# A change to a kernel

A Trainium2 kernel in raw Bass. Each change is traced through the code before it is run; then its result is given, and at the end why.

## The inputs

The reference program's inputs, by name, type and shape:

~~~text
x: float32 [16, 128, 256]
ctx_2048: float32 [16, 128, 256]
mask_BxS2_if1: int32 [16, 128]
L0_attn_W_to_kv: float32 [64, 256]
L0_attn_W_compress: float32 [32, 64]
L0_attn_ln_gamma: float32 [32]
L0_attn_ln_beta: float32 [32]
L0_attn_W_q_comp: float32 [32, 32]
L0_attn_W_kv_comp: float32 [64, 32]
L0_attn_W_comp2lat: float32 [64, 32]
L0_attn_W_out_res: float32 [256, 64]
L0_attn_b_out_res: float32 [256]
L0_xattn_w_q: float32 [256, 256]
L0_xattn_w_k: float32 [64, 256]
L0_xattn_w_v: float32 [64, 256]
L0_xattn_w_o: float32 [256, 256]
L0_xattn_b_o: float32 [256]
L0_ffn_gate_weight: float32 [32, 256]
L0_ffn_gate_up_proj: float32 [32, 192, 256]
L0_ffn_down_proj: float32 [32, 256, 96]
~~~

## The kernel

This version passes the check below. Parts that the changes do not touch are left out, as marked.

~~~python
import itertools
import concourse.bass as bass
from concourse import mybir
from contextlib import ExitStack
NB, P, D = 16, 128, 256
KC = D // P
NE, NI, TOP = 32, 96, 8
SENT = 7
NG, HG, HD = 8, 4, 8
GD = NG * HD
# ... lines 11 to 16 stand in the diff
H = 64
VW = 66
NTOK = NB * P
SLOTS = NTOK // P
NFULL = NTOK * SENT // P
NBLK = NFULL + NE
# ... lines 23 to 30 left out
PITCH = 304
NRING = 5
PADS_ACT = {q: (q - 1,) for q in range(1, 11)}
PADS_SP = {4: (10, 11), **{q: (q + 7,) for q in range(5, 25)}}
DONE = [(max(NA + NE, SENT * (last + 1) + NE) + 1) // 2 for last in EPOCH]
FETCH = {**{44 + 2 * b: b for b in range(6)}, **{57 + 2 * b: 6 + b for b in range(5)}, **{67 + 2 * b: 11 + b for b in range(3)}}
LATE = (2, 4)
# ... lines 38 to 58 stand in the diff
           "sc3": 82.6, "sc4": 84.5, "sc5": 86.4, "sc6": 87.7},
# ... lines 60 to 72 stand in the diff
    with ExitStack() as ctx:
        def sb(name, shape, dt=f32):
            return ctx.enter_context(nc.sbuf_tensor(name, shape, dt))
        def two(name, shape, dt=f32):
            return [sb(f"{name}_{p}", shape, dt) for p in range(2)]
        scalars, used = sb("scalars", [P, 64]), iter(range(64))
        def one():
# ... lines 80 to 86 left out
        con = sb("con", [P, C1])
        ident = con[:, 0:P]
        causal, causalT = con[:, P:2 * P], con[:, 2 * P:3 * P]
        at0 = 3 * P
        cos = con[:, at0:at0 + 2 * DC]
# ... lines 92 to 98 stand in the diff
        iota_e, at0 = cob[:, at0:at0 + NE], at0 + NE
        iota_i, at0 = cob[:, at0:at0 + NFULL], at0 + NFULL
        iota_s, at0 = cob[:, at0:at0 + SLOTS], at0 + SLOTS
        diag, at0 = cob[:, at0:at0 + NE], at0 + NE
# ... lines 103 to 109 stand in the diff
        gb_sb, bo_sb = sb("gb_sb", [DC, 2]), sb("bo_sb", [P, D])
        wq_sb, wo_sb, wkv_sb = sb("wq_sb", [P, KC, D]), sb("wo_sb", [P, KC, D]), sb("wkv_sb", [P, KC, 2 * GD])
        pool_a = sb("pool_a", [P, 18 * D])
        xin, x1, xn, xnT, x1n, x1nT, o_nat, oT2, xTs = ([pool_a[:, (2 * n + p) * D:(2 * n + p + 1) * D] for p in range(2)] for n in range(9))
        l_tokv, l_outres = xTs[0][0:DL, :], xTs[1][0:DL, :]
# ... lines 115 to 122 stand in the diff
        veps = {n: [one(), one()] for n in LN}
        rstd = {n: [one(), one()] for n in LN}
        chat, chT = two("chat", [P, DC]), two("chT", [P, P])
        rope_c, rope_s, qk = (two(n, [P, 2 * DC]) for n in ("rope_c", "rope_s", "qk"))
        v_sb, qkT = two("v_sb", [P, VW]), two("qkT", [P, 2, P])
        nmax, den, rden = ([one(), one()] for _ in range(3))
# ... lines 129 to 136 stand in the diff
        va_g = [v[:, 0:NG * (HD + 1)].rearrange("p (g d) -> p g d", g=NG) for v in va]
        NM = sb("NM", [P, HG, P])
# ... lines 139 to 145 stand in the diff
        nlmax = [one(), one()]
        ev, mr1, mr2 = two("ev", [P, NE + TOP]), sb("mr1", [P, NE + TOP]), sb("mr2", [P, NE + TOP])
        e8, e7, kept, out8, e8k = (sb(n, [P, TOP]) for n in ("e8", "e7", "kept", "out8", "e8k"))
        tot, rtot, ksum, rk = (one() for _ in range(4))
        cum = [sb(f"cum{n}", [P, 2 * TOP]) for n in range(4)]
# ... lines 151 to 162 left out
        pad = sb("pad", [P, PITCH])
        pause = sb("pause", [P, 320])
# ... lines 165 to 176 left out
        NFIN = 5
        fin = [pool_a[:, 18 * D - SENT * D:]] + [u[:, 0:SENT * D].bitcast(f32) for u in (KA_all, Q2_all)] + [spent[:, n * SENT * D:(n + 1) * SENT * D] for n in range(2)]
        total = [wo_sb[:, 0, :], wo_sb[:, 1, :]] + [VC[:, n, 2:4, :].rearrange("p h n -> p (h n)") for n in range(2)]
        two_rows = NM[:, :, :].rearrange("p h n -> p (h n)")
        def place(b):
            return b % 3 if b < NB - 2 else 3 + b - (NB - 2)
        bank = [ctx.enter_context(nc.psum_tensor(f"bank{n}", [P, 512], f32)) for n in range(8)]
        R_PS, V_PS, RING = bank[0:2], bank[2], bank[3:8]
# ... lines 185 to 195 stand in the diff
                 "XT xtc gu th av bv hT hts Y yc w k dst fsum fadd").split()
# ... lines 197 to 203 stand in the diff
        def landed(b, n=1):
            return 16 * n * (b // 2 + 1)
        def pads(eng, experts):
            for n in experts:
                row = eng.value_load(tbl_i[0:1, 2 * NBLK + n:2 * NBLK + n + 1], min_val=0, max_val=NE * REG * P - P)
                eng.dma_start(rows[bass.ds(row, P), :], pad[:, :]).then_inc(S["padded"], 16)
        def stored(eng, q):
            eng.wait_ge(S["pr"][q % FEED], 32 * (q // FEED + 1))
# ... lines 212 to 216 left out
        def _(sp):
            def small(name, *loads):
                for dst, src in loads:
                    sp.dma_start(dst, src).then_inc(S[name], 16)
            def ldx(b):
                if b >= 2:
                    sp.wait_ge(S["x1"], nth("x1", b - 2))
                if b != 1:
                    sp.dma_start(xin[b % 2][:, :], x[b]).then_inc(S["x_in"][b % 2], 16)
                if b == 0:
                    small("w_first", (con[:, :], con1))
                    small("w_small", (l_outres, woutresT), (l_c2l, wc2l), (gb_sb[:, :], gb))
                    sp.wait_ge(S["zw"], 2)
                    small("w_small", (wqkv_sb[0:DC, :], wqkv), (wback[DC:DC + 1, :], bout))
            def ldc(b):
                if b >= 2:
                    sp.wait_ge(S["kv"], nth("kv", b - 2))
                sp.dma_start(ctx_sb[b % 2][:, :, :], ctxT[b]).then_inc(S["ctx_in"][b % 2], 16)
# ... lines 235 to 244 stand in the diff
            def w(n):
                def f(_):
                    if n < 8:
                        k, e = n // 4, n % 4 * 8
                        small("wgu", (wgu_sb[:, k, e:e + 8, :], wgu[:, k, e:e + 8, :]))
# ... lines 250 to 253 left out
            def n3(b):
                if b == 1:
                    sp.wait_ge(S["pad"], 2)
                    sp.dma_start(rows[NE * REG * P:, :], pad[:, :]).then_inc(S["dummy"], 16)
            def store(b):
                sp.wait_ge(S["fadd"], nth("fadd", b))
                sp.dma_start(out[b], total[b % 4]).then_inc(S["out"][b % 4], 16)
            schedule("SP", {"ldx": ldx, "ldc": ldc, "n3": n3, **{f"w{n}": w(n) for n in range(10)}})
            sp.wait_ge(S["lists"], 1)
# ... lines 263 to 267 left out
            for q in range(NPAIR):
# ... lines 269 to 278 left out
                for j in range(2):
                    at = NBLK + 2 * q + j
# ... lines 281 to 291 left out
            for n in range(4):
                sp.wait_ge(S["out"][n], 16 * NB // 4)
        @block.gpsimd
        def _(pool):
            gp = nc.gpsimd
            gp.memset(pad[:, :], 0.0).then_inc(S["pad"], 1)
            gp.memset(wqkv_sb[:, :], 0.0).then_inc(S["zw"], 1)
            gp.memset(wback[:, :], 0.0).then_inc(S["zw"], 1)
            gp.memset(half[:, :], -0.5).then_inc(S["setup_g"], 1)
            gp.memset(eps[:, :], EPS).then_inc(S["setup_g"], 1)
            for p in range(2):
                gp.memset(chT[p][:, :], 0.0).then_inc(S["setup_g"], 1)
                gp.memset(v_sb[p][:, DC:], 1.0).then_inc(S["setup_g"], 1)
# ... lines 305 to 311 stand in the diff
            pool.wait_ge(S["ve"], 1)
            gp.tensor_tensor(rstd["ln1"][0][:, :], veps["ln1"][0][:, :], half[:, :], ALU.pow).then_inc(S["rs1"], 1)
            for p in range(2):
                gp.memset(va[p][:, NG * (HD + 1):], 0.0).then_inc(S["setup_g"], 1)
                gp.memset(vaL[p][:, :], 0.0).then_inc(S["vl"], 1)
                pool.wait_ge(S["vl"], 3 * p + 1)
                for u in range(2):
                    gp.memset(vaL[p][u * H:u * H + H, :].rearrange("p (n c) -> p n c", c=H)[:, :, 32 * u + HD:32 * u + HD + 1], 1.0).then_inc(S["vl"], 1)
                    pool.wait_ge(S["vl"], 3 * p + 2 + u)
                gp.memset(va_g[p][:, :, HD:HD + 1], 1.0).then_inc(S["setup_g"], 1)
                gp.memset(ev[p][:, NE:], -5.0).then_inc(S["setup_g"], 1)
                gp.memset(rowb[p][:, ROW:], 0.0).then_inc(S["setup_g"], 1)
            gp.memset(e7[:, SENT:], -5.0).then_inc(S["setup_g"], 1)
            gp.memset(stack[:, 0:NE], 0.0).then_inc(S["setup_g"], 1)
            for c in cum:
                gp.memset(c[:, 0:TOP], 0.0).then_inc(S["setup_g"], 1)
            gp.memset(ones[:, :], 1.0).then_inc(S["setup_g"], 1)
            gp.memset(ones16[:, :], 1.0).then_inc(S["setup_g"], 1)
            gp.memset(Msum[1][:, :], 0.0).then_inc(S["setup_g"], 1)
            steps_done = itertools.count(2)
            def inv_std(ln, sm, sr, b):
                pool.wait_ge(S[sm], nth(sm, b))
                gp.tensor_tensor(veps[ln][b % 2][:, :], mv[ln][b % 2][:, 1:2], eps[:, :], ALU.add).then_inc(S["ve"], 1)
                pool.wait_ge(S["ve"], next(steps_done))
                gp.tensor_tensor(rstd[ln][b % 2][:, :], veps[ln][b % 2][:, :], half[:, :], ALU.pow).then_inc(S[sr], 1)
            def r1(b):
                if b > 0:
                    inv_std("ln1", "mv1", "rs1", b)
            def r4(b):
                inv_std("lnc", "mvc", "rsc", b)
            def r7(b):
                pool.wait_ge(S["rc"], nth("rc", b))
                pool.wait_ge(S["rsn"], nth("rsn", b))
                gp.tensor_tensor(qk[b % 2][:, :], rope_c[b % 2][:, :], rope_s[b % 2][:, :], ALU.add).then_inc(S["qk"], 1)
            def r13(b):
# ... lines 347 to 357 stand in the diff
                pool.wait_ge(S["x1"], nth("x1", b))
                gp.tensor_tensor(x2[:, b, :], x1[b % 2][:, :], bo_sb[:, :], ALU.add).then_inc(S["x1b"], 1)
            def wo_(b):
                inv_std("ln3", "mv3", "rs3", b)
            def xT(b):
                if b == 0:
                    pool.wait_ge(S["w_con"], 2 * 16)
                if b >= 2:
                    pool.wait_ge(S["sc"][b % 2], landed(b - 2, SENT))
                if b == 0:
                    gp.tensor_copy(pad[:, ROW - 1:ROW], tok8[:, NB:NB + 1]).then_inc(S["pad"], 1)
                gp.tensor_copy(rowb[b % 2][:, ROW - 1:ROW], tok8[:, b:b + 1]).then_inc(S["tokrow"], 1)
            def sc(k):
                def f(b):
                    if k == 0:
                        pool.wait_ge(S["tokrow"], nth("tokrow", b))
# ... lines 374 to 379 left out
                    gp.indirect_dma_start(out=rows, out_offset=bass.IndirectOffsetOnAxis(ap=idx[b % 2][:, k:k + 1], axis=0),
                                          in_=rowb[b % 2][:, :], in_offset=None).then_inc(S["sc"][b % 2], 16)
                return f
            schedule("POOL", {"kL": kL, "r1": r1, "r4": r4, "r7": r7, "r13": r13, "r17": r17, "wo": wo_, "xT": xT, **{f"sc{k}": sc(k) for k in range(SENT)}})
            for q in range(NPAIR):
                pool.wait_ge(S["yc"], nth("yc", q))
                pool.wait_ge(S["dst"], nth("dst", q))
                for j in range(2):
                    gp.indirect_dma_start(out=parts, out_offset=bass.IndirectOffsetOnAxis(ap=dst[q % NDST][:, j:j + 1], axis=0),
                                          in_=yb[q % FEED][:, j, :], in_offset=None, bounds_check=NTOK * SENT - 1, oob_is_err=False).then_inc(S["pr"][q % FEED], 16)
        @block.scalar
        def _(act):
            ac = nc.scalar
            for dst, src in ((l_comp, wcompT), (l_tokv, wtokv)):
                act.dma_start(dst, src).then_inc(S["w_tok"], 16)
            def copy(o, i):
                return ac.activation(o, i, ACT.Copy)
            act.wait_ge(S["setup_p"], 1)
            copy(wc[:, :, :], V_PS[:, 0:KC * DC].rearrange("p (k c) -> p k c", k=KC)).then_inc(S["folded"], 1)
# ... lines 399 to 405 stand in the diff
            def r7(b):
                act.wait_ge(S["rsn"], nth("rsn", b))
                copy(v_sb[b % 2][:, 0:DC], R_PS[b % 2][:, 4 * DC:5 * DC]).then_inc(S["v_sb"], 1)
            def r8(b):
                if b == 0:
                    act.wait_ge(S["setup_g"], 10)
                act.wait_ge(S["qkT"], nth("qkT", b))
                copy(qkT[b % 2][0:DC, :, :], R_PS[b % 2][0:DC, 0:2 * P].rearrange("p (a n) -> p a n", a=2)).then_inc(S["qkT_sb"], 1)
                if b == 0:
                    act.wait_ge(S["zw"], 2)
                    act.wait_ge(S["setup_p"], 2)
                    copy(wback[0:DC, :], V_PS[0:DC, 0:D]).then_inc(S["folded"], 1)
            def r10(b):
                act.wait_ge(S["smax"], nth("smax", b))
                ac.activation(prob[b % 2][:, :], R_PS[b % 2][:, 0:P], ACT.Exp, bias=nmax[b % 2][:, :], accum_out=den[b % 2][:, :]).then_inc(S["p"], 1)
            def r11(b):
                act.wait_ge(S["pT"], nth("pT", b))
                copy(probT[b % 2][:, :], R_PS[b % 2][:, 0:P]).then_inc(S["pT_sb"], 1)
            def r12(b):
                act.wait_ge(S["oT"], nth("oT", b))
                copy(oT_sb[b % 2][0:DC + 1, :], R_PS[b % 2][0:DC + 1, 0:P]).then_inc(S["oT_sb"], 1)
            def r15(b):
                act.wait_ge(S["x1nT"], nth("x1nT", b))
                copy(x1nT[b % 2][:, :], R_PS[b % 2][:, 0:D]).then_inc(S["x1nT_sb"], 1)
            def r16(b):
                act.wait_ge(S["q"], nth("q", b))
                copy(qN[b % 2][:, :, 0:2, :], R_PS[b % 2][:, 0:D].rearrange("p (a c) -> p a c", c=QR).unsqueeze(2).to_broadcast([P, HG * 2, 2, QR])).then_inc(S["qh"], 1)
            def q_rows(hf):
                def f(b):
# ... lines 435 to 446 stand in the diff
                    act.wait_ge(S["pv"], nth("pv", b - 2, 2))
                copy(va_g[b % 2][:, :, 0:HD], o[:, GD:2 * GD].rearrange("p (g d) -> p g d", g=NG))
                if b == 0:
                    act.wait_ge(S["vl"], 6)
# ... lines 451 to 453 left out
                last.then_inc(S["va"], 1)
            def kT(b):
                o = ring_bank("kT", b)
                act.wait_ge(S["kT"], nth("kT", b))
                if b >= 2:
# ... lines 459 to 480 stand in the diff
                    act.wait_ge(S["pv"], nth("pv", b, n + 1))
                    if b > 0:
                        act.wait_ge(S["vt"], nth("vt", b - 1, n + 1))
                    copy(VC[:, n, :, :].rearrange("p h n -> p (h n)"), V_PS[:, :]).then_inc(S["vc"], 1)
                return f
            def oT_(b):
                act.wait_ge(S["oT2"], nth("oT2", b))
                copy(oT2[b % 2][:, :], ring_bank("oT", b)[:, 0:D]).then_inc(S["oT2_sb"], 1)
            def xT(b):
                act.wait_ge(S["xT"], nth("xT", b))
                copy(xTs[b % 2][:, :], ring_bank("xT", b)[:, 0:D]).then_inc(S["xT_sb"], 1)
            def g1(b):
                if b == 0:
                    act.wait_ge(S["setup_g"], 19)
                act.wait_ge(S["nlmax"], nth("nlmax", b))
                ac.activation(ev[b % 2][:, 0:NE], ring_bank("lg", b)[:, 0:NE], ACT.Exp, bias=nlmax[b % 2][:, :]).then_inc(S["eall"], 1)
# ... lines 497 to 545 left out
        def _(dve):
# ... lines 547 to 550 left out
                v.bn_aggr(mv[ln][b % 2][:, :], st[ln][b % 2][:, :]).then_inc(S[sm], 1)
            def normal(ln, o, src, b):
                return v.tensor_scalar(o, src, mv[ln][b % 2][:, 0:1], rstd[ln][b % 2][:, :], ALU.subtract, ALU.mult)
            def mi(_):
                dve.wait_ge(S["w_first"], 16)
# ... lines 556 to 571 stand in the diff
            def r2(b):
                dve.wait_ge(S["rs1"], nth("rs1", b))
                normal("ln1", xn[b % 2][:, :], xin[b % 2][:, :], b).then_inc(S["xn"], 1)
                if b == 0:
                    dve.wait_ge(S["w_tok"], 2 * 16)
                    dve.wait_ge(S["w_small"], 5 * 16)
                    v.tensor_tensor(l_outres, l_outres, l_tokv, ALU.add).then_inc(S["setup_v"], 1)
            def r4(b):
                dve.wait_ge(S["c"], nth("c", b))
                stats("lnc", R_PS[b % 2][:, 0:DC], "mvc", b)
            def r5(b):
                dve.wait_ge(S["rsc"], nth("rsc", b))
                normal("lnc", chat[b % 2][:, :], R_PS[b % 2][:, 0:DC], b).then_inc(S["chat"], 1)
            def r6(b):
                if b == 0:
                    dve.wait_ge(S["setup_g"], 6)
                dve.wait_ge(S["chatT"], nth("chatT", b))
                v.tensor_scalar(chT[b % 2][0:DC, :], R_PS[b % 2][0:DC, 0:P], gb_sb[:, 0:1], gb_sb[:, 1:2], ALU.mult, ALU.add).then_inc(S["chT"], 1)
            def r7(b):
# ... lines 591 to 593 left out
            def r9(b):
                dve.wait_ge(S["ss"], nth("ss", b))
                v.tensor_reduce(nmax[b % 2][:, :], R_PS[b % 2][:, 0:P], AX, ALU.max, negate=True).then_inc(S["smax"], 1)
            def r10(b):
                dve.wait_ge(S["p"], nth("p", b))
                v.reciprocal(rden[b % 2][:, :], den[b % 2][:, :]).then_inc(S["rden"], 1)
            def r13(b):
# ... lines 601 to 604 left out
                v.scalar_tensor_tensor(x1[b % 2][:, :], R_PS[b % 2][:, 0:D], rden[b % 2][:, :], xin[b % 2][:, :], ALU.mult, ALU.add).then_inc(S["x1"], 1)
                dve.wait_ge(S["x1"], nth("x1", b))
                stats("ln2", x1[b % 2][:, :], "mv2", b)
            def r14(b):
                dve.wait_ge(S["rs2"], nth("rs2", b))
                normal("ln2", x1n[b % 2][:, :], x1[b % 2][:, :], b).then_inc(S["x1n"], 1)
            def r16(b):
                dve.wait_ge(S["qh"], nth("qh", b))
# ... lines 613 to 632 stand in the diff
                    heads = ring_bank(f"vt{n}", b)[:, :].rearrange("p (h g d) -> p g h d", h=HG, g=4)
                    rd = rdx[b % 2][:, :].rearrange("p (n g h) -> p n g h", n=2, g=4)[:, n, :, :].unsqueeze(3)
                    dve.wait_ge(S["vt"], nth("vt", b, n + 1))
                    v.reciprocal(rd, heads[:, :, :, HD:HD + 1]).then_inc(S["rdx"], 1)
                    dve.wait_ge(S["rdx"], nth("rdx", b, n + 1))
                    v.tensor_tensor(o_nat[b % 2][:, n * P:(n + 1) * P].rearrange("p (g h d) -> p g h d", g=4, h=HG), heads[:, :, :, 0:HD],
                                    rd.to_broadcast([P, 4, HG, HD]), ALU.mult).then_inc(S["on"], 1)
                return f
            def wo_(b):
                dve.wait_ge(S["wo"], nth("wo", b))
                dve.wait_ge(S["x1b"], nth("x1b", b))
                v.tensor_tensor(x2[:, b, :], ring_bank("wo", b)[:, 0:D], x2[:, b, :], ALU.add).then_inc(S["x2"], 1)
                dve.wait_ge(S["x2"], nth("x2", b))
                stats("ln3", x2[:, b, :], "mv3", b)
            def n3(b):
# ... lines 648 to 651 left out
            def g1(b):
# ... lines 653 to 658 left out
            def g2(b):
# ... lines 660 to 664 left out
                v.tensor_copy(e7[:, 0:SENT], e8[:, 0:SENT]).then_inc(S["e8"], 1)
            def g3(b):
# ... lines 667 to 669 left out
            def g4(b):
# ... lines 671 to 674 left out
            def g5(b):
                dve.wait_ge(S["rtot"], nth("rtot", b))
                v.tensor_scalar(cum[0][:, TOP:], e8[:, :], rtot[:, :], None, ALU.mult).then_inc(S["cu"], 1)
# ... lines 678 to 693 left out
                    v.tensor_tensor(cum[n + 1][:, TOP:], cum[n][:, TOP:], cum[n][:, TOP - by:2 * TOP - by], ALU.add).then_inc(S["cu"], 1)
# ... lines 695 to 699 left out
                v.tensor_scalar(out8[:, :], cum[3][:, TOP - 1:2 * TOP - 1], KEEP, -5.0, ALU.is_ge, ALU.mult).then_inc(S["keep"], 1)
# ... lines 701 to 733 left out
            def la1(_):
# ... lines 735 to 745 left out
                v.scalar_tensor_tensor(nmine[:, :], begun[:, :], whole[:, :], low[:, :], ALU.min, ALU.subtract).then_inc(S["grp"], 1)
            def la2(_):
                dve.wait_ge(S["tab"], 2)
                v.tensor_copy(excl[:, :], ring_bank("la2", 0)[:, 0:1]).then_inc(S["cums"], 1)
                dve.wait_ge(S["cums"], 1)
                v.tensor_tensor(incl[:, :], excl[:, :], nmine[:, :], ALU.add).then_inc(S["cums"], 1)
                v.scalar_tensor_tensor(v2[:, :], old[:, :], eblk, excl[:, :], ALU.add, ALU.subtract).then_inc(S["cums"], 1)
                chosen(NA)
                dve.wait_ge(S["cums"], 4)
                v.scalar_tensor_tensor(oh[:, 0:NA], iota_i[:, 0:NA], incl[:, :], ge[:, 0:NA], ALU.is_lt, ALU.mult, accum_out=taken[:, :]).then_inc(S["cums"], 1)
                dve.wait_ge(S["cums"], 5)
                picked(NA)
            def la3(_):
# ... lines 759 to 765 stand in the diff
            v.tensor_scalar(cc[:, 0:2], GU_PS[1][:, 0:2], float(P - 1), None, ALU.add).then_inc(S["grp"], 1)
            dve.wait_ge(S["grp"], 8)
            v.tensor_tensor(vr[:, :], cc[:, 0:1], erow, ALU.add).then_inc(S["grp"], 1)
            blocks_up_to(begun, 3, 0)
            blocks_up_to(old, 4, 1)
            dve.wait_ge(S["grp"], 11)
            v.tensor_scalar(pickp[:, :], diag, vr[:, :], None, ALU.mult).then_inc(S["pick"], 1)
            v.scalar_tensor_tensor(nmine[:, :], begun[:, :], old[:, :], taken[:, :], ALU.subtract, ALU.subtract).then_inc(S["grp"], 1)
            v.tensor_tensor(low[:, :], old[:, :], taken[:, :], ALU.add).then_inc(S["grp"], 1)
# ... lines 775 to 832 left out
                v.tensor_tensor(two_rows, f[:, 0:2 * D], f[:, 2 * D:4 * D], ALU.add).then_inc(S["fsum"], 1)
                dve.wait_ge(S["fsum"], nth("fsum", b, 1))
                v.tensor_tensor(two_rows, two_rows, f[:, 4 * D:6 * D], ALU.add).then_inc(S["fsum"], 1)
# ... lines 836 to 840 left out
                v.tensor_tensor(total[b % 4], two_rows[:, 0:D], two_rows[:, D:], ALU.add).then_inc(S["fsum"], 1)
                dve.wait_ge(S["fsum"], nth("fsum", b, 3))
                v.tensor_tensor(total[b % 4], total[b % 4], f[:, 6 * D:], ALU.add).then_inc(S["fsum"], 1)
# ... lines 844 to 867 left out
        def _(pe):
# ... lines 869 to 895 left out
            def r4(b):
# ... lines 897 to 903 left out
            def r6(b):
                pe.wait_ge(S["chat"], nth("chat", b))
                t.transpose(R_PS[b % 2][0:DC, 0:P], chat[b % 2][:, :], ident).then_inc(S["chatT"], 1)
            def r7(b):
# ... lines 908 to 917 left out
            def r9(b):
# ... lines 919 to 927 left out
            def r13(b):
# ... lines 929 to 932 left out
            def r15(b):
                pe.wait_ge(S["x1n"], nth("x1n", b))
                halves(R_PS[b % 2], x1n[b % 2]).then_inc(S["x1nT"], 1)
            def r16(b):
# ... lines 937 to 940 left out
            def q_half(hf):
                def f(b):
                    if hf == 0:
                        pe.wait_ge(S["qh"], nth("qh", b))
                        pe.wait_ge(S["ql"], nth("ql", b))
                    else:
                        pe.wait_ge(S["Q2"], nth("Q2", b, 1))
                    for h in range(HG):
                        last = t.transpose(R_PS[b % 2][0:CR, h * P:(h + 1) * P], qN[b % 2][:, 2 * h + hf, :, :].rearrange("p a c -> p (a c)").bitcast(f32), ident)
                    last.then_inc(S["qT"], 1)
                return f
            def kv(b):
# ... lines 953 to 955 left out
                pe.wait_ge(S["ctx_in"][b % 2], landed(b))
                for k in range(KC):
                    last = t.matmul(o[:, 0:2 * GD], ctx_sb[b % 2][:, k, :], wkv_sb[:, k, :], start=k == 0, stop=k == KC - 1)
                last.then_inc(S["kv"], 1)
            def kT(b):
# ... lines 961 to 983 stand in the diff
            def s_(i):
                hf, kind = i // 3, i % 3
                def f(b):
# ... lines 987 to 994 stand in the diff
                    t.matmul(o[:, :].rearrange("p (a n) -> p a n", n=H), nident[:, :], later.unsqueeze(1).to_broadcast([P, 2 * HG, H]),
# ... lines 996 to 1004 stand in the diff
            def pv(n):
                out4 = V_PS[:, :].rearrange("p (h n) -> p h n", h=HG)
                def f(b):
                    if n > 0:
                        pe.wait_ge(S["vc"], nth("vc", b, n))
                    elif b > 0:
                        pe.wait_ge(S["vc"], nth("vc", b - 1, 2))
# ... lines 1012 to 1017 left out
                    for k in range(4):
                        u, at = k // 2, H * 2 * n + 32 * k
# ... lines 1020 to 1023 left out
            def vt(n):
# ... lines 1025 to 1035 left out
            def wo_(b):
# ... lines 1037 to 1074 left out
            def T_(q):
                pe.wait_ge(S["bl"][q % FEED], 32 * (q // FEED + 1))
                if q >= 2:
                    pe.wait_ge(S["xtc"], nth("xtc", q - 2))
                for j in range(2):
                    for k in range(KC):
# ... lines 1081 to 1087 stand in the diff
                last = max(k for k in range(len(USES)) if k % NRING == n)
                step, of = USES[last]
                name, k = READ[step]
                pe.wait_ge(S[name], nth(name, of, k))
# ... lines 1092 to 1103 left out
            pe.wait_ge(S["wgu"], 8 * 16)
# ... lines 1105 to 1108 left out
            def gu(q, j):
# ... lines 1110 to 1163 left out
def shape_constants(np):
# ... lines 1165 to 1169 left out
    inv = (1.0 / np.float32(10000.0) ** (np.arange(0, DC, 2, dtype=np.float32) / np.float32(DC))).astype(np.float32)
    f = p.astype(np.float32)[:, None] * inv[None, :]
    cos, sin = np.concatenate([np.cos(f)] * 2, 1), np.concatenate([-np.sin(f), np.sin(f)], 1)
    scale = np.float32(1.0) / np.sqrt(np.float32(DC))
    at = 3 * P
# ... lines 1175 to 1182 stand in the diff
    d[0, at:at + NE], d[2, at:at + NE] = e * SLOTS * P, e * (REG - SLOTS) * P
    d[1, at:at + NE], at = 1, at + NE
    d[:, at:at + NE], at = e[None, :], at + NE
    d[:, at:at + NFULL], at = i[None, :], at + NFULL
    d[:, at:at + SLOTS], at = (np.arange(SLOTS)[None, :] + 1) * P, at + SLOTS
# ... lines 1188 to 1192 left out
def kernel(**inputs):
# ... lines 1194 to 1200 left out
    wq, wkv = a["L0_attn_W_q_comp"].T, a["L0_attn_W_kv_comp"].T
    wk, wv = wkv[:, :DC], wkv[:, DC:]
    turn = np.concatenate([np.arange(DC // 2, DC), np.arange(DC // 2)])
    xq = a["L0_xattn_w_q"].reshape(NG, HG, HD, D).transpose(1, 0, 2, 3).reshape(D, D)
    con1, con2 = shape_constants(np)
# ... lines 1206 to 1212 stand in the diff
        "gateT": cols(a["L0_ffn_gate_weight"]),
        "wtokv": a["L0_attn_W_to_kv"],
        "wcompT": a["L0_attn_W_compress"].T,
        "woutresT": a["L0_attn_W_out_res"].T,
        "wc2l": a["L0_attn_W_comp2lat"],
# ... lines 1218 to 1234 left out
~~~

## The check

Each version is built for the chip and then run in the instruction-level simulator with its race detector on. The run must end, and the outputs must be finite and agree with the reference within bounds. A version can fail by a data race, a semaphore race, a deadlock, NaN or inf, wrong values, a read of memory that it has not written, or a refusal by the build. The simulator fills memory that was never written with NaN and refuses most reads of bytes that still belong to an earlier tile. The race detector takes semaphore waits and drains, with what follows from them, as order. Queue order serves between TensorE's matmuls and transposes, except in the row-tile case below; on another engine it does not order a compute instruction's write after an earlier compute instruction's read, whatever the distance. It also counts as data races, when nothing orders them, two engines on one PSUM bank and 32-partition quadrant, reads included; two matmuls from different row tiles of one tiling mode into one bank and quadrant; and two Pool instructions in which different Q7 cores both read or both write the same 16 partitions, the cores being counted from each operand's start partition. A wait on an engine's compute instruction covers its earlier compute instructions. Most reads of SBUF or PSUM bytes last written under another tensor's name are refused, padding included.

## Change 1, to the kernel above

~~~diff
--- before.py
+++ after.py
@@ -11,6 +11,8 @@
 DL, DC = 64, 32
 QR = GD // 2
 CR = 3 * QR
+KR = CR + 1
+MR = KR + NG
 BIG = 1e30
 EPS = 1e-5
 KEEP = 0.8
@@ -38,21 +40,21 @@
 FEED = 4
 NDST = 8
 PAUSE_FROM = 13
-C1 = 3 * P + 4 * DC + 2 * NG
+C1 = 3 * P + 4 * DC + NG
 C2 = P + NE + NE + NFULL + SLOTS + NE + 4 + TOP + NB + 1
 PERIOD = 18.74
 AT = {
     "PE": {"r3": -7.6, "r4": -3.9, "r6": 0.5, "r7": 3.5, "kv": 5.8, "r8": 6.8, "r9": 7.9, "r11": 9.9, "r12": 11.9, "kT": 12.6, "r13": 15.3,
-           "r15": 19.6, "r16": 21, "r17": 23.7, "r17b": 25.7, "mx0": 27.1, "mx1": 27.7, "mx2": 28.2, "mx3": 28.8, "mx4": 29.5, "mx5": 30.2,
-           "mx6": 30.9, "mx7": 31.5, "c": 32.9, "s0": 34.5, "s1": 35.6, "s2": 36.1, "s3": 36.6, "s4": 37.1, "s5": 37.6, "pv0": 38.6, "pv1": 41.3,
+           "r15": 19.6, "r16": 21, "r17": 23.7, "r17b": 25.7, "mx0": 27.1, "mx1": 27.7, "mx2": 28.4, "mx3": 29.2, "mx4": 30.1, "mx5": 31,
+           "c": 32.9, "s0": 34.5, "s1": 35.6, "s2": 36.1, "s3": 36.6, "s4": 37.1, "s5": 37.6, "pv0": 38.6, "pv1": 41.3,
            "vt0": 42.9, "vt1": 44.9, "oT": 48, "wo": 50.8, "xT": 56.9, "lg": 59.3, "T0": 60.5 + (NB - 1) * PERIOD, "T1": 61 + (NB - 1) * PERIOD, "rk": 62.9, "la1": 74.5 + (SEEN - 1) * PERIOD,
            "la2": 80 + (SEEN - 1) * PERIOD, "la3": 86.2 + (SEEN - 1) * PERIOD},
     "ACT": {"r3": -7.4, "mk": -7, "r7": 5.7, "kv": 6.3, "r8": 7.3, "r10": 8.2, "r11": 9.3, "r12": 12, "kT": 12.5, "r15": 19.9, "r16": 21.9,
            "r17": 24.6, "r17b": 26.4, "c": 33.8, "s0": 34.9, "s1": 36.4, "s2": 37, "s3": 37.6, "s4": 38.1, "s5": 39.4, "pv0": 40, "pv1": 41.8,
            "oT": 47.9, "xT": 57.8, "g1": 60.1, "xt0": 60.5 + (NB - 1) * PERIOD, "xt1": 61 + (NB - 1) * PERIOD},
     "DVE": {"r1": -17.3, "r2": -9.9, "mi": -9.85, "r4": -3.1, "r5": -1.1, "r6": 1.1, "r7": 4.8, "kv": 7.6, "r9": 8.6, "r10": 14.1, "r13": 16.1,
-           "r14": 18.5, "mk": 20.3, "r16": 22.7, "mx0": 27.9, "mx1": 28.6, "mx2": 29.2, "mx3": 29.8, "mx4": 30.4, "mx5": 31, "mx6": 31.6,
-           "mx7": 32.2, "vt0": 43.5, "vt1": 45.4, "wo": 51.8, "n3": 55.7, "g1": 58.7, "g2": 60.6, "g3": 61.3, "g4": 61.5, "g5": 61.8, "g6": 62.1,
+           "r14": 18.5, "mk": 20.3, "r16": 22.7, "mx0": 27.9, "mx1": 28.6, "mx2": 29.3, "mx3": 30.2, "mx4": 31, "mx5": 31.8,
+            "vt0": 43.5, "vt1": 45.4, "wo": 51.8, "n3": 55.7, "g1": 58.7, "g2": 60.6, "g3": 61.3, "g4": 61.5, "g5": 61.8, "g6": 62.1,
            "po": 62.9, "g7": 64, "g8": 73.7, "g9": 74.2, "g10": 75.2, "g11": 75.4, "g12": 75.6, "g13": 75.8, "la1": 77.4 + (SEEN - 1) * PERIOD,
            "la2": 83 + (SEEN - 1) * PERIOD, "la3": 86.5 + (SEEN - 1) * PERIOD},
     "POOL": {"r1": -12, "r4": -2.2, "r7": 3.9, "r13": 17.4, "kL": 29.5, "r17": 46.3, "wo": 51.5, "xT": 60, "sc0": 74.6, "sc1": 77.4, "sc2": 80.5,
@@ -60,13 +62,13 @@
     "SP": {"ldx": -6.0, "ldc": -2.0, "n3": 42.5, **{f"w{n}": 25.0 + 12.0 * n for n in range(10)}}}
 ONCE = {"mi", "mk", "la1", "la2", "la3", "T0", "T1", "xt0", "xt1"} | {f"w{n}" for n in range(10)}
 ORDER = {e: [(s, b) for _, s, b in sorted((at + PERIOD * b, s, b) for s, at in steps.items() for b in range(NB) if s not in ONCE or b == 0)] for e, steps in AT.items()}
-READ = {"kv": ("klo", 1), "kT": ("KA", 1), **{f"mx{u}": ("rmax", u + 1) for u in range(8)}, "c": ("Q3c", 1),
+READ = {"kv": ("klo", 1), "kT": ("KA", 1), **{f"mx{u}": ("rmax", u + 1) for u in range(6)}, "c": ("Q3c", 1),
         **{f"s{i}": ("e", i + 1) for i in range(6)}, **{f"vt{n}": ("on", n + 1) for n in range(2)},
         "oT": ("oT2_sb", 1), "wo": ("x2", 1), "xT": ("xT_sb", 1), "lg": ("eall", 1), "rk": ("pt", 1),
         "la1": ("grp", 2), "la2": ("cums", 1), "la3": ("lists", 2)}
 USES = [(s, b) for s, b in ORDER["PE"] if s in READ]
 TURN = {use: k for k, use in enumerate(USES)}
-def decoder_kernel(nc, x, ctxT, mask, maskT, wgu, wd, gateT, wtokv, wcompT, woutresT, wc2l, wqkv, gb, bout, bo,
+def decoder_kernel(nc, x, ctxT, maskT, wgu, wd, gateT, wtokv, wcompT, woutresT, wc2l, wqkv, gb, bout, bo,
                    wq, wkv, wo, con1, con2, out):
     f32, f32r, bf16, i32 = mybir.dt.float32, mybir.dt.float32r, mybir.dt.bfloat16, mybir.dt.int32
     ALU, ACT, AX = mybir.AluOpType, mybir.ActivationFunctionType, mybir.AxisListType.X
@@ -92,7 +94,6 @@
         sin = con[:, at0 + 2 * DC:at0 + 4 * DC]
         at0 += 4 * DC
         own8 = con[:, at0:at0 + NG]
-        sel8 = con[:, at0 + NG:at0 + 2 * NG]
         cob = sb("cob", [P, C2])
         strict, at0 = cob[:, 0:P], P
         base, at0 = cob[:, at0:at0 + NE], at0 + NE
@@ -103,7 +104,7 @@
         ecol, eblk, erow, prow = (cob[:, at0 + n:at0 + n + 1] for n in range(4))
         iota_k, tok8 = cob[:, at0 + 4:at0 + 4 + TOP], cob[:, at0 + 4 + TOP:]
         nident, causalr, causTr = (sb(n, [P, P], f32r) for n in ("nident", "causalr", "causTr"))
-        causLr = sb("causLr", [P, H], f32r)
+        causLr, causHr = sb("causLr", [P, H], f32r), sb("causHr", [P, H], f32r)
         strict16, base16, ones16, ones = sb("strict16", [P, P], bf16), sb("base16", [P, NE], bf16), sb("ones16", [P, P], bf16), sb("ones", [P, P])
         half, eps = one(), one()
         wc, wback, wqkv_sb = sb("wc", [P, KC, DC]), sb("wback", [P, D]), sb("wqkv_sb", [P, 5 * DC])
@@ -115,8 +116,8 @@
         l_comp, l_c2l = o_nat[0][0:DL, 0:DC], o_nat[0][0:DL, DC:2 * DC]
         x2 = sb("x2", [P, NB, D])
         ctx_sb = two("ctx_sb", [P, KC, P])
-        mcol = sb("mcol", [P, 2 * NB], i32)
-        maskn, padcol = sb("maskn", [P, NB * P], f32r), sb("padcol", [P, 2 * NB])
+        mcol = sb("mcol", [P, NB], i32)
+        padcol = sb("padcol", [P, NB])
         LN = ("ln1", "lnc", "ln2", "ln3")
         st = {n: two("st_" + n, [P, 6]) for n in LN}
         mv = {n: two("mv_" + n, [P, 2]) for n in LN}
@@ -129,8 +130,9 @@
         prob, probT, oT_sb = (two(n, [P, P]) for n in ("prob", "probT", "oT_sb"))
         qN = two("qN", [P, HG * 2, 3, QR], f32r)
         Q2_all = sb("Q2", [P, 2 * 2 * HG * P], f32r)
-        Q2 = [Q2_all[:, p * 2 * HG * P:(p + 1) * 2 * HG * P].rearrange("p (f h n) -> p f h n", f=2, h=HG) for p in range(2)]
-        kN = two("kN", [P, 2, 3, QR], f32r)
+        Q2 = [Q2_all[:, p * 2 * HG * P:(p + 1) * 2 * HG * P].rearrange("p (f a h n) -> p f a h n", f=2, a=2, h=HG) for p in range(2)]
+        kN = two("kN", [P, 2, MR + 1], f32r)
+        kN3 = [k[:, :, 0:CR].rearrange("p f (t c) -> p f t c", t=3) for k in kN]
         KA_all = sb("KA", [P, 2 * NG * P], f32r)
         KA = [KA_all[:, p * NG * P:(p + 1) * NG * P].rearrange("p (g m) -> p g m", g=NG) for p in range(2)]
         va = two("va", [P, NG * (HD + 1) + 32])
@@ -139,7 +141,6 @@
         PT = sb("PT", [P, NG, HG, P])
         KL = sb("KL", [P, NG * H], f32r)
         vaL = [PT[:, 6, 2 * p:2 * p + 2, :].rearrange("p h n -> p (h n)") for p in range(2)]
-        mrow = PT[:, 0:4, :, :].rearrange("p s h n -> p (s h n)").bitcast(i32)
         VC = sb("VC", [P, 2, HG, P])
         rdx = two("rdx", [P, NG * HG])
         rowb = two("rowb", [P, PITCH])
@@ -185,11 +186,11 @@
         XT_PS, GU_PS, HT_PS, Y_PS = bank[0:2], bank[2:4], [bank[4], bank[7]], bank[5:7]
         def ring_bank(use, b):
             return RING[TURN[use, b] % NRING]
-        PER = dict(Q2=2, qT=2, mx=8, rmax=8, s=6, e=6, pv=2, vc=2, vt=2, rdx=2, on=2, cu=4, gu=2, keep=2, mr1=2, e8=2, fsum=4)
+        PER = dict(Q2=2, qT=2, mx=6, rmax=6, s=6, e=6, pv=2, vc=2, vt=2, rdx=2, on=2, cu=4, gu=2, keep=2, mr1=2, e8=2, fsum=4)
         names = ("w_tok w_first w_kv w_small w_more w_con wgu wd mcol setup_v setup_g setup_p folded zw "
                  "mv1 rs1 xn xnT xnT_sb c mvc rsc chat chatT chT qkv rc rsn qk v_sb qkT qkT_sb "
                  "ss smax p rden pT pT_sb oT oT_sb o1 x1 mv2 rs2 x1b x1n x1nT x1nT_sb q qh ql qT Q2 "
-                 "pause kv klo va vl kl kT sel KA pc mk tokrow pad dummy padded "
+                 "pause kv klo va vl kl kT one KA pc tokrow pad dummy padded "
                  "mx rmax cT Q3c s e pv vc vt rdx on oT2 oT2_sb wo x2 ve mv3 rs3 x2n "
                  "xT xT_sb lg nlmax eall e8 mr1 M16 rtot cu keep e8k mr2 ce0 rk ce rnk pt p8 idx ms "
                  "tab snap grp cums pick lists "
@@ -197,7 +198,7 @@
         S = {n: ctx.enter_context(nc.semaphore("s_" + n)) for n in names}
         def several(name, n):
             S[name] = [ctx.enter_context(nc.semaphore(f"s_{name}{k}")) for k in range(n)]
-        for name, n in (("x_in", 2), ("ctx_in", 2), ("m_in", 4), ("sc", 2), ("bl", FEED), ("pr", FEED), ("fin", NFIN), ("out", 4)):
+        for name, n in (("x_in", 2), ("ctx_in", 2), ("sc", 2), ("bl", FEED), ("pr", FEED), ("fin", NFIN), ("out", 4)):
             several(name, n)
         def nth(name, b, k=1):
             return b * PER.get(name, 1) + k
@@ -235,10 +236,7 @@
                 if b == 0:
                     small("w_kv", (wkv_sb[:, :, :], wkv))
                     sp.dma_start(xin[1][:, :], x[1]).then_inc(S["x_in"][1], 16)
-                    small("mcol", (mcol[:, 0:NB], maskT), (mcol[0:H, NB:], maskT[0:H, :]), (mcol[H:P, NB:], maskT[0:H, :]))
-                    for c in range(4):
-                        n = NB * P // 4
-                        sp.dma_start(mrow[:, c * n:(c + 1) * n], mask[c * n:(c + 1) * n].partition_broadcast(P)).then_inc(S["m_in"][c], 16)
+                    small("mcol", (mcol[:, :], maskT))
                     small("w_more", (wq_sb[:, :, :], wq), (wo_sb[:, :, :], wo), (gate_sb[:, :, :], gateT))
                     small("w_con", (bo_sb[:, :], bo))
                     small("w_con", (cob[:, :], con2))
@@ -305,7 +303,7 @@
             for p in range(2):
                 gp.memset(qkT[p][:, :, :], 0.0).then_inc(S["setup_g"], 1)
                 gp.memset(oT_sb[p][:, :], 0.0).then_inc(S["setup_g"], 1)
-            gp.memset(NM[:, :, :], 0.0).then_inc(S["setup_g"], 1)
+            gp.memset(NM[:, :, :], 1.0).then_inc(S["setup_g"], 1)
             pool.wait_ge(S["setup_g"], 2)
             pool.wait_ge(S["mv1"], 1)
             gp.tensor_tensor(veps["ln1"][0][:, :], mv["ln1"][0][:, 1:2], eps[:, :], ALU.add).then_inc(S["ve"], 1)
@@ -347,11 +345,9 @@
                 inv_std("ln2", "mv2", "rs2", b)
             def kL(b):
                 pool.wait_ge(S["KA"], nth("KA", b))
-                if b == 0:
-                    pool.wait_ge(S["sel"], 2)
-                else:
+                if b > 0:
                     pool.wait_ge(S["s"], nth("s", b - 1, 6))
-                gp.tensor_copy(KL[:, :].rearrange("p (g m) -> p g m", g=NG), KA[b % 2][:, :, 0:H]).then_inc(S["kl"], 1)
+                gp.tensor_copy(KL[0:MR, :].rearrange("p (g m) -> p g m", g=NG), KA[b % 2][0:MR, :, 0:H]).then_inc(S["kl"], 1)
             def r17(b):
                 if b == 0:
                     pool.wait_ge(S["w_con"], 2 * 16)
@@ -399,7 +395,7 @@
             def mk(_):
                 act.wait_ge(S["w_first"], 16)
                 for p in range(2):
-                    copy(KA[p][CR:P, :, :], sel8[CR:P, :].unsqueeze(2).to_broadcast([P - CR, NG, P])).then_inc(S["sel"], 1)
+                    copy(Q2[p][CR:KR, :, :, :, :].rearrange("p f a h n -> p (f a h n)"), own8[CR:KR, 0:1].to_broadcast([1, 2 * HG * P])).then_inc(S["one"], 1)
             def r3(b):
                 act.wait_ge(S["xnT"], nth("xnT", b))
                 copy(xnT[b % 2][:, :], R_PS[b % 2][:, 0:D]).then_inc(S["xnT_sb"], 1)
@@ -435,12 +431,12 @@
                     act.wait_ge(S["qT"], nth("qT", b, hf + 1))
                     if hf == 0 and b >= 2:
                         act.wait_ge(S["s"], nth("s", b - 2, 6))
-                    copy(Q2[b % 2][0:CR, hf, :, :], R_PS[b % 2][0:CR, :].rearrange("p (h n) -> p h n", h=HG)).then_inc(S["Q2"], 1)
+                    copy(Q2[b % 2][0:CR, hf, :, :, :], R_PS[b % 2][0:CR, :].rearrange("p (h a n) -> p a h n", h=HG, a=2)).then_inc(S["Q2"], 1)
                 return f
             def kv(b):
                 o = ring_bank("kv", b)
                 act.wait_ge(S["kv"], nth("kv", b))
-                copy(kN[b % 2][:, :, 0:3:2, :], o[:, 0:GD].rearrange("p (f c) -> p f c", f=2).unsqueeze(2).to_broadcast([P, 2, 2, QR]))
+                copy(kN3[b % 2][:, :, 0:3:2, :], o[:, 0:GD].rearrange("p (f c) -> p f c", f=2).unsqueeze(2).to_broadcast([P, 2, 2, QR]))
                 if b == 0:
                     act.wait_ge(S["setup_g"], 19)
                 if b >= 2:
@@ -459,22 +455,18 @@
                     act.wait_ge(S["s"], nth("s", b - 2, 6))
                 for g in range(NG):
                     hf = g // HG
-                    last = ac.activation(KA[b % 2][0:CR, g, :], o[0:CR, hf * P:(hf + 1) * P], ACT.Copy, scale=own8[0:CR, g:g + 1])
+                    last = ac.activation(KA[b % 2][0:MR, g, :], o[0:MR, hf * P:(hf + 1) * P], ACT.Copy, scale=own8[0:MR, g:g + 1])
                 last.then_inc(S["KA"], 1)
             def c(b):
                 act.wait_ge(S["cT"], nth("cT", b))
-                copy(Q2[b % 2][CR:P, :, :, :].rearrange("p f h n -> p f (h n)"), ring_bank("c", b)[CR:P, :].unsqueeze(1).to_broadcast([P - CR, 2, HG * P])).then_inc(S["Q3c"], 1)
+                copy(Q2[b % 2][CR:MR, :, :, :, :].rearrange("p f a h n -> p f (a h n)"), ring_bank("c", b)[CR:MR, :].unsqueeze(1).to_broadcast([MR - CR, 2, HG * P])).then_inc(S["Q3c"], 1)
             def s_(i):
                 def f(b):
                     act.wait_ge(S["s"], nth("s", b, i + 1))
-                    if i == 0:
-                        act.wait_ge(S["pc"], 1)
-                        act.wait_ge(S["mk"], 4)
                     if b > 0 and i % 3 == 0:
                         act.wait_ge(S["pv"], nth("pv", b - 1, i // 3 + 1))
-                    pad_of = b + NB * (i % 3 == 2)
                     ac.activation(PT[:, i, :, :].rearrange("p h n -> p (h n)"), ring_bank(f"s{i}", b)[:, :], ACT.Exp,
-                                  bias=padcol[:, pad_of:pad_of + 1], scale=float(HD) ** -0.5).then_inc(S["e"], 1)
+                                  scale=float(HD) ** -0.5).then_inc(S["e"], 1)
                 return f
             def pv(n):
                 def f(b):
@@ -556,16 +548,15 @@
                 v.tensor_scalar(nident[:, :], ident, -BIG, None, ALU.mult).then_inc(S["setup_v"], 1)
                 v.tensor_copy(causalr[:, :], causal).then_inc(S["setup_v"], 1)
                 v.tensor_copy(causTr[:, :], causalT)
+                for p in range(2):
+                    v.tensor_scalar(kN[p][:, :, KR:MR], ident[:, 0:2 * NG].rearrange("p (f g) -> p f g", f=2), 0.0, 1.0, ALU.mult, ALU.add)
+                v.tensor_copy(causHr[0:H, :], causal[0:H, 0:H])
+                v.tensor_copy(causHr[H:P, :], causal[H:P, H:P])
                 v.tensor_copy(causLr[0:H, :], causalT[0:H, 0:H])
                 v.tensor_copy(causLr[H:P, :], causalT[H:P, H:P]).then_inc(S["setup_v"], 1)
             def mk(_):
-                dve.wait_ge(S["mcol"], 3 * 16)
+                dve.wait_ge(S["mcol"], 16)
                 v.tensor_scalar(padcol[:, :], mcol[:, :], 0.0, -BIG, ALU.is_equal, ALU.mult).then_inc(S["pc"], 1)
-                n = 4 * P
-                for c in range(4):
-                    dve.wait_ge(S["m_in"][c], 16)
-                    v.scalar_tensor_tensor(maskn[:, c * n:(c + 1) * n].rearrange("p (t m) -> p t m", t=4), mrow[:, c * n:(c + 1) * n].rearrange("p (t m) -> p t m", t=4),
-                                           0.0, causal.unsqueeze(1).to_broadcast([P, 4, P]), ALU.is_equal, ALU.max).then_inc(S["mk"], 1)
             def r1(b):
                 dve.wait_ge(S["x_in"][b % 2], landed(b))
                 stats("ln1", xin[b % 2][:, :], "mv1", b)
@@ -613,20 +604,26 @@
                 v.tensor_tensor(qN[b % 2][:, :, 2, :], R_PS[b % 2][:, 0:D].rearrange("p (a c) -> p a c", c=QR),
                                 qN[b % 2][:, :, 0, :].bitcast(f32), ALU.subtract).then_inc(S["ql"], 1)
             def kv(b):
+                if b == 0:
+                    dve.wait_ge(S["pc"], 1)
                 dve.wait_ge(S["va"], nth("va", b))
-                v.tensor_tensor(kN[b % 2][:, :, 1, :], ring_bank("kv", b)[:, 0:GD].rearrange("p (f c) -> p f c", f=2),
-                                kN[b % 2][:, :, 0, :].bitcast(f32), ALU.subtract).then_inc(S["klo"], 1)
+                v.tensor_copy(kN[b % 2][:, :, CR:KR], padcol[:, b:b + 1].unsqueeze(1).to_broadcast([P, 2, 1]))
+                v.tensor_tensor(kN3[b % 2][:, :, 1, :], ring_bank("kv", b)[:, 0:GD].rearrange("p (f c) -> p f c", f=2),
+                                kN3[b % 2][:, :, 0, :].bitcast(f32), ALU.subtract).then_inc(S["klo"], 1)
             def mx(u):
-                hg, hf = u % HG, u // HG
+                pair, at = u % 3, KR + HG * (u // 3)
                 def f(b):
                     if u == 0 and b == 0:
                         dve.wait_ge(S["setup_g"], 11)
                     dve.wait_ge(S["mx"], nth("mx", b, u + 1))
                     if u == 0 and b > 0:
                         dve.wait_ge(S["cT"], nth("cT", b - 1))
-                    at = CR + HG * HG * hf
-                    v.tensor_reduce(NM[:, hg, at:at + HG * HG].rearrange("p (g h) -> p g h", h=HG)[:, :, hg],
-                                    ring_bank(f"mx{u}", b)[:, :].rearrange("p (g m) -> p g m", g=HG), AX, ALU.max, negate=True).then_inc(S["rmax"], 1)
+                    scores = ring_bank(f"mx{u}", b)[:, :]
+                    if pair < 2:
+                        last = v.tensor_reduce(NM[:, 2 + pair, at:at + HG], scores.rearrange("p (g m) -> p g m", g=HG), AX, ALU.max, negate=True)
+                    else:
+                        last = v.tensor_reduce(NM[:, 0:2, at:at + HG], scores.rearrange("p (a g m) -> p a g m", a=2, g=HG), AX, ALU.max, negate=True)
+                    last.then_inc(S["rmax"], 1)
                 return f
             def on(n):
                 def f(b):
@@ -759,7 +756,7 @@
                 dve.wait_ge(S["tab"], 3)
                 listed(0, NA, ring_bank("la3", 0))
             schedule("DVE", {"la1": la1, "la2": la2, "la3": la3, "mi": mi, "mk": mk, "r1": r1, "r2": r2, "r4": r4, "r5": r5, "r6": r6, "r7": r7, "r9": r9, "r10": r10, "r13": r13, "r14": r14, "r16": r16,
-                      "kv": kv, **{f"mx{u}": mx(u) for u in range(8)}, "vt0": on(0), "vt1": on(1), "wo": wo_, "n3": n3,
+                      "kv": kv, **{f"mx{u}": mx(u) for u in range(6)}, "vt0": on(0), "vt1": on(1), "wo": wo_, "n3": n3,
                       "g1": g1, "g2": g2, "g3": g3, "g4": g4, "g5": g5, **{f"g{6 + n}": sums(n) for n in range(3)}, "g9": g9, "g10": g10, "g11": g11,
                       "g12": g12, "g13": g13, "po": po})
             dve.wait_ge(S["tab"], 4)
@@ -961,23 +958,34 @@
                 o = ring("kT", b)
                 pe.wait_ge(S["klo"], nth("klo", b))
                 for hf in range(2):
-                    last = t.transpose(o[0:CR, hf * P:(hf + 1) * P], kN[b % 2][:, hf, :, :].rearrange("p a c -> p (a c)").bitcast(f32), ident)
+                    last = t.transpose(o[0:MR, hf * P:(hf + 1) * P], kN[b % 2][:, hf, 0:MR].bitcast(f32), ident)
                 last.then_inc(S["kT"], 1)
             def mx(u):
-                hg, hf = u % HG, u // HG
+                pair, hf = u % 3, u // 3
+                def queries(b, half, pair):
+                    return Q2[b % 2][0:KR, hf, half, 2 * pair:2 * pair + 2, :].rearrange("p h n -> p (h n)")
                 def f(b):
                     o = ring(f"mx{u}", b)
                     if u == 0:
+                        if b == 0:
+                            pe.wait_ge(S["one"], 2)
                         pe.wait_ge(S["KA"], nth("KA", b))
                         pe.wait_ge(S["Q2"], nth("Q2", b, 2))
-                        pe.wait_ge(S["mk"], 4)
-                    t.matmul(o[:, :], Q2[b % 2][0:CR, hf, hg, :], KA[b % 2][0:CR, HG * hf:HG * hf + HG, :].rearrange("p g m -> p (g m)"), start=True, stop=False)
-                    t.matmul(o[:, :].rearrange("p (g m) -> p g m", g=HG), nident[:, :], maskn[:, b * P:(b + 1) * P].unsqueeze(1).to_broadcast([P, HG, P]),
-                             start=False, stop=True).then_inc(S["mx"], 1)
+                    keys = KA[b % 2][0:KR, HG * hf:HG * hf + HG, :]
+                    if pair < 2:
+                        t.matmul(o[:, :], queries(b, 1, pair), keys.rearrange("p g m -> p (g m)"), start=True, stop=False)
+                        last = t.matmul(o[:, :].rearrange("p (g m) -> p g m", g=HG)[:, :, H:], nident[:, :], causHr[:, :].unsqueeze(1).to_broadcast([P, HG, H]),
+                                        start=False, stop=True)
+                    else:
+                        t.matmul(o[:, :].rearrange("p (a m) -> p a m", m=H), nident[:, :], causHr[:, :].unsqueeze(1).to_broadcast([P, 2 * HG, H]),
+                                 start=True, stop=False)
+                        for n in range(2):
+                            last = t.matmul(o[:, 2 * P * n:2 * P * (n + 1)].rearrange("p (g m) -> p g m", g=HG), queries(b, 0, n), keys[:, :, 0:H], start=False, stop=n == 1)
+                    last.then_inc(S["mx"], 1)
                 return f
             def c(b):
                 o = ring("c", b)
-                pe.wait_ge(S["rmax"], nth("rmax", b, 8))
+                pe.wait_ge(S["rmax"], nth("rmax", b, 6))
                 for h in range(HG):
                     last = t.transpose(o[:, h * P:(h + 1) * P], NM[:, h, :], ident)
                 last.then_inc(S["cT"], 1)
@@ -987,8 +995,6 @@
                     o = ring(f"s{i}", b)
                     if i == 0:
                         pe.wait_ge(S["Q3c"], nth("Q3c", b))
-                        if b == 0:
-                            pe.wait_ge(S["sel"], 2)
                     if i == 2:
                         pe.wait_ge(S["kl"], nth("kl", b))
                     later = causTr[:, H:] if kind < 2 else causLr[:, :]
@@ -996,9 +1002,9 @@
                              start=True, stop=False)
                     for u in range(2):
                         if kind < 2:
-                            keys, queries = KA[b % 2][:, HG * hf + 2 * kind + u, :], Q2[b % 2][:, hf, :, H:]
+                            keys, queries = KA[b % 2][0:MR, HG * hf + 2 * kind + u, :], Q2[b % 2][0:MR, hf, 1, :, :]
                         else:
-                            keys, queries = KL[:, P * (2 * hf + u):P * (2 * hf + u + 1)], Q2[b % 2][:, hf, :, 0:H]
+                            keys, queries = KL[0:MR, P * (2 * hf + u):P * (2 * hf + u + 1)], Q2[b % 2][0:MR, hf, 0, :, :]
                         last = t.matmul(o[:, 2 * P * u:2 * P * (u + 1)].rearrange("p (h n) -> p h n", h=HG), keys, queries, start=False, stop=u == 1)
                     last.then_inc(S["s"], 1)
                 return f
@@ -1081,7 +1087,7 @@
                         last = t.transpose(XT_PS[q % 2][:, j * D + k * P:j * D + (k + 1) * P], xblk[q % FEED][:, j, k * P:(k + 1) * P], ident)
                 last.then_inc(S["XT"], 1)
             schedule("PE", {"T0": lambda _: T_(0), "T1": lambda _: T_(1), "la1": la1, "la2": la2, "la3": la3, "r3": r3, "r4": r4, "r6": r6, "r7": r7, "r8": r8, "r9": r9, "r11": r11, "r12": r12, "r13": r13, "r15": r15, "r16": r16,
-                      "r17": q_half(0), "r17b": q_half(1), "kv": kv, "kT": kT, **{f"mx{u}": mx(u) for u in range(8)}, "c": c,
+                      "r17": q_half(0), "r17b": q_half(1), "kv": kv, "kT": kT, **{f"mx{u}": mx(u) for u in range(6)}, "c": c,
                       **{f"s{i}": s_(i) for i in range(6)}, "pv0": pv(0), "pv1": pv(1), "vt0": vt(0), "vt1": vt(1), "oT": oT_, "wo": wo_,
                       "xT": xT, "lg": lg, "rk": rk_})
             def vacated(n):
@@ -1175,8 +1181,9 @@
     c[:, at:at + 2 * DC] = np.concatenate([cos * scale, cos], 1)
     c[:, at + 2 * DC:at + 4 * DC] = np.concatenate([sin * scale, sin], 1)
     at += 4 * DC
-    c[:, at:at + NG] = (p[:, None] // HD) % HG == np.arange(NG)[None, :] % HG
-    c[:, at + NG:at + 2 * NG] = (p[:, None] % 32) // HG == np.arange(NG)[None, :]
+    c[0:CR, at:at + NG] = (p[0:CR, None] // HD) % HG == np.arange(NG)[None, :] % HG
+    c[CR, at:at + NG] = 1
+    c[KR:MR, at:at + NG] = np.eye(NG)
     d = np.zeros((P, C2), np.float32)
     e, i = np.arange(NE), np.arange(NFULL)
     d[:, 0:P], at = p[:, None] < p[None, :], P
@@ -1206,7 +1213,6 @@
     arrays = {
         "x": a["x"],
         "ctxT": a["ctx_2048"].transpose(0, 2, 1).reshape(NB, KC, P, P).transpose(0, 2, 1, 3),
-        "mask": a["mask_BxS2_if1"].reshape(NB * P),
         "maskT": a["mask_BxS2_if1"].T,
         "wgu": a["L0_ffn_gate_up_proj"].transpose(2, 0, 1).reshape(KC, P, NE, 2 * NI).transpose(1, 0, 2, 3),
         "wd": a["L0_ffn_down_proj"].transpose(2, 0, 1),
~~~

### Trace

1. The diff, hunk by hunk.
 - Constants: `KR = CR + 1` = 97 and `MR = KR + NG` = 105 (CR = 96).
 - `C1` loses 8 columns. `AT` drops mx6 and mx7 and retimes mx2 to mx5. `READ`, `PER` and the loops go to 6 mx steps, so ring turns shift.
 - The `mask` argument, `mrow`, `maskn`, `sel8` and semaphores `m_in`, `mk`, `sel` go. `one` and `causHr` come. `mcol` and `padcol` shrink to [P, 16].
 - `Q2` becomes (f, a, h, n). `kN` becomes [P, 2, 106] with view `kN3`. `NM` starts at 1.0.
 - Pool `kL` copies 105 rows. ACT `mk` writes Q2 row 96. ACT kT writes KA rows 0:105, c writes Q2 rows 96:105, and s loses its bias.
 - DVE `mi` fills kN columns 97:105 and causHr. DVE `mk` writes only padcol. DVE `kv` gains a `pc` wait and a padcol copy. DVE `mx` reduces into new NM slots.
 - PE kT, mx and s use the new row counts. Host `own8` gets new rows, and the `mask` input goes.

2. Shapes of Q2. One slot is 2·4·128 = 1024 columns, and 2·2·4·64 = 1024. `q_rows` writes [96, 2, 4, 64] from `"p (h a n) -> p a h n"`, the same shape. Closed.

3. Does the NM slot order match Q2's (a, h, n)? For pair 0 and 1, `queries(b, 1, pair)` gives output partition hh·64 + n for late queries of head 2·pair + hh. The maximum goes to `NM[:, 2 + pair, at:at + HG]`. After the c transpose its column is (2 + pair)·128 + hh·64 + n = 256 + (2·pair + hh)·64 + n, which is a = 1, h = 2·pair + hh. For pair 2, the early queries land in slots 0 and 1, columns 0 to 255, a = 0. `at` is 97 for hf = 0 and 101 for hf = 1, so groups 0 to 7 fill columns 97 to 104. Row 96 of the transpose is the untouched 1.0. The layout closes.

4. Do KA's rows agree? `kN[:, :, KR:MR]` is ident·0 + 1 = 1. Transposed and scaled by `c[KR:MR, at:at + NG] = np.eye(NG)`, rows 97 to 104 select group g. Row 96 is padcol scaled by `c[CR, at:at + NG] = 1`. These match step 3.

5. Is the mx mask right? For late queries, keys 0 to 63 are always allowed, and `[:, :, H:]` adds nident times causHr over keys 64 to 127. causHr holds the two diagonal 64×64 blocks of `causal`, and partition hh·64 + n uses row n of one of them. For early queries it covers the 64 keys in all 8 (slot, group) pieces. The Trainium skill's PSUM page says a matmul without `first_mm` adds where the bit is set. In pair 2 the nident matmul covers all 512 columns with start=True, and the two score matmuls then add into columns 0:256 and 256:512. Closes.

6. Operand legality. Contractions are over 97, 105 or 128 rows starting at partition 0. The writes at partition 96 cover 1 or 9 partitions. KL's copy is SBUF to SBUF on Pool, starting at partition 0 on both sides. The outputs stay within one bank of 512 fp32. kN column 105 is never written and never read, since the transpose takes `0:MR`. Nothing is refused here.

7. Removed waits. `sel` guarded KA rows 96:128; those rows now come from the ACT kT activation, and `kL` waits on `KA`. PE s(0) waits on `Q3c`, which follows cT, rmax, mx and hence `KA`. The ACT s wait on `pc` goes with its bias. The row of ones is covered by `pe.wait_ge(S["one"], 2)`, with two increments in ACT `mk`. When c(b) rewrites row 96, it waits on cT(b), which follows rmax(b, 6), so mx(b) has finished reading. Closed.

8. Ring turns, by times modulo 18.74. Does any use need a read that comes later? Steady order: s5 0.12, xT, lg, vt0, kv, rk, vt1, mx0 8.36, mx1, mx2, mx3 10.46, oT 10.52, mx4 11.36, mx5 12.26, kT 12.6, wo, c 14.16, s0 to s4. Five turns back, mx4 needs the mx0 read (9.16), kT needs the mx2 read (10.56), wo 13.32 needs the mx3 read (11.46), c needs the oT read (10.42), and s1 16.86 needs the mx5 read (13.06). All are earlier. No cycle appears in the ring.

9. Who writes padcol before its first new reader? The reader has moved from ACT's s steps (34.9 and later) to DVE kv:
 `if b == 0: dve.wait_ge(S["pc"], 1)`
 then `v.tensor_copy(kN[b % 2][:, :, CR:KR], padcol[:, b:b + 1]...)`.
 The only printed increment of `pc` is in DVE `mk`: `v.tensor_scalar(padcol[:, :], mcol[:, :], 0.0, -BIG, ALU.is_equal, ALU.mult).then_inc(S["pc"], 1)`.
 Both are DVE steps. Which is issued first?

10. `ORDER` sorts each engine's steps by `at + PERIOD * b`. On DVE, kv has 7.6, so (kv, 0) sits at 7.6. `mk` is in `ONCE` and keeps `"mk": 20.3`, so (mk, 0) sits at 20.3. The DVE sequence for small times is r1(0) −17.3, r2(0) −9.9, mi −9.85, r4, r5, r6, r7, then kv(0) at 7.6, r9(0) 8.6, r10(0) 14.1, r13(0) 16.1, r14(0) 18.5, mk 20.3. kv(1) at 26.34 would come after mk, but kv(0) precedes it.

11. Could something else raise `pc`? ACT has its own step named `mk`, at −7, but it increments `one` (formerly `sel`), not `pc`. SP's `small("mcol", ...)` raises `mcol`, not `pc`. The body of `schedule` is left out; `ORDER` is the printed order that it has to follow, and the retimed `AT` entries give `mk` no earlier place.

12. Consequence. At kv(0), DVE waits for pc ≥ 1 while pc is 0. The instruction that would raise it stands later on the same in-order queue (the Trainium skill describes the Vector queue as strict FIFO). DVE never reaches `mk`. `klo` is then never raised, so PE blocks at kT(0) on `pe.wait_ge(S["klo"], ...)`. KA stays unwritten, and ACT, Pool and SP stop on what follows. No timing of the other engines can release it.

13. Remaining places, briefly. `mk` itself waits on `mcol` ≥ 16, and one DMA now raises it by 16: correct. `own8` rows 105 to 127 are not used as scales. The removed mask loads have no waiter left among the printed lines.

14. Weighing. The layout, mask and ring changes close. The certain fault is the own-queue wait: kv(0) at 7.6 waits on a semaphore that only mk at 20.3 raises. It holds on every schedule and is met in the first block, before any value could be compared. The forecast is a hang.

Verdict before the run: it deadlocks (chance of passing: 3 in 100).

### Result

The version deadlocked.

~~~text
DeadlockException: Deadlock detected!
simulate(): machine quiescent with 43 timeline(s) still parked — deadlock:
  core 0 I-3063: parked on SemWait { wait: SyncWait { sync_type: semaphore, id: 120, ant_name: Some("s_mvc"), wait_mode: sem_ge_imm, wait_value: Some(2), wait_reg: None }, receive_overhead_ns: 35 }
  core 0 I-4502: parked on SemWait { wait: SyncWait { sync_type: semaphore, id: 133, ant_name: Some("s_smax"), wait_mode: sem_ge_imm, wait_value: Some(1), wait_reg: None }, receive_overhead_ns: 8 }
[cut]
~~~

## Trying a fix

Steps 9 to 12 found it. The parked waits fit DVE stopped in kv(0) on `pc`: `s_smax` ≥ 1 needs r9(0), and `s_mvc` ≥ 2 needs r4(1), both later. The message is cut. DVE `mk` has to precede kv(0); its `AT` entry decides that.

~~~diff
--- before.py
+++ after.py
@@ -54,5 +54,5 @@
            "oT": 47.9, "xT": 57.8, "g1": 60.1, "xt0": 60.5 + (NB - 1) * PERIOD, "xt1": 61 + (NB - 1) * PERIOD},
     "DVE": {"r1": -17.3, "r2": -9.9, "mi": -9.85, "r4": -3.1, "r5": -1.1, "r6": 1.1, "r7": 4.8, "kv": 7.6, "r9": 8.6, "r10": 14.1, "r13": 16.1,
-           "r14": 18.5, "mk": 20.3, "r16": 22.7, "mx0": 27.9, "mx1": 28.6, "mx2": 29.3, "mx3": 30.2, "mx4": 31, "mx5": 31.8,
+           "r14": 18.5, "mk": 7.5, "r16": 22.7, "mx0": 27.9, "mx1": 28.6, "mx2": 29.3, "mx3": 30.2, "mx4": 31, "mx5": 31.8,
             "vt0": 43.5, "vt1": 45.4, "wo": 51.8, "n3": 55.7, "g1": 58.7, "g2": 60.6, "g3": 61.3, "g4": 61.5, "g5": 61.8, "g6": 62.1,
            "po": 62.9, "g7": 64, "g8": 73.7, "g9": 74.2, "g10": 75.2, "g11": 75.4, "g12": 75.6, "g13": 75.8, "la1": 77.4 + (SEEN - 1) * PERIOD,
~~~

At 7.5 `mk` sorts after r7(0) and before kv(0), so `pc` is raised before its wait. Its own wait, `mcol` ≥ 16, depends on SP's ldc(0), which has no DVE wait ahead of it in the printed lines. No count, bank or space total changes. The remaining risk is a second fault hidden behind the deadlock, in the new mask rows, the broadcast shapes or an ordering in a left-out line. Chance of passing: 85 in 100.

The patched version passed the check.

The pass confirms the cure: DVE's `mk` now runs before kv(0) waits on `pc`, with the early `padcol` reader kept. The patch gives up no part of the change. The DVE steps that sort from r9(0) up to the old place of `mk` now also stand behind the `mcol` load, through `mk`, which kv(0) needs anyway. The row, mask and ring hunks passed together, none tested alone; the patched version was not run on a chip. No other printed place needs mending.

## Why change 1 failed

The rule is the code's issue order plus the Vector queue being strict FIFO in the Trainium skill: an increment issued behind the wait that needs it can never arrive. In the kernel before the change, the printed `pc` wait was in ACT's `s_`, at 34.9 on another engine, so `mk` at 20.3 on DVE could still run. A chip would hang too; not run there.

The trace in hindsight. The trace's forecast was right, by the right cause. Steps 9 and 10 decided it, and step 11 supports them.

Step 10 is false in "The DVE sequence for small times is": it omits r1(1) at 1.44, r2(1) at 8.84, r4(1) at 15.64, r5(1) at 17.64, r6(1) at 19.84 and r1(2) at 20.18. The order of kv(0) and `mk` is unaffected.

Step 7 is too wide in "those rows now come from the ACT kT activation": that activation writes `KA` rows 0 to 104 only, and no printed step fills rows 105 to 127 as the old `mk` did. The printed `KA` and `KL` operands stop at row 96 in mx and at row 104 in s and kL, so nothing follows from it.

Step 12 is likely false in "so PE blocks at kT(0)": r11(0) at 9.9 and r12(0) at 11.9 stand before kT(0) at 12.6, and ACT stops at r10(0). PE's waits there are left out.

Step 11 rested on the left-out `schedule`. Changing the `AT` entry alone ended the deadlock, which bears that reading out. The patched version's pass supports the layout, mask and ring checks in the simulator only.

To carry over. When a change moves the first reader of a once-computed buffer to an earlier step, recompute the sorted position of its writer; if writer and waiting reader share one in-order queue, the writer must come first.
